# A change to a kernel

A Trainium2 kernel in Tile for eight cores. Each change is traced through the code before it is run; then its result is given, and at the end why.

## The inputs

From the reference program:

~~~python
kernel_name = 'mk_conv_preact_d2_conv_nchw512_f38dea'
~~~

The reference program's inputs, by name, type and shape, before any split over the cores:

~~~text
x: bfloat16 [8, 512, 32, 32]
L0_conv_Wq: bfloat16 [512, 512]
L0_conv_bq: bfloat16 [512]
L0_conv_Wk: bfloat16 [512, 512]
L0_conv_bk: bfloat16 [512]
L0_conv_Wv: bfloat16 [512, 512]
L0_conv_bv: bfloat16 [512]
L1_conv_weight: bfloat16 [512, 512, 3, 3]
L1_conv_bias: bfloat16 [512]
L1_conv_mask_weight: bfloat16 [512]
L1_conv_filter: bfloat16 [512, 1]
~~~

## The kernel

This version passes the check below.

~~~python
import concourse.bass as bass
import concourse.tile as tile
from concourse import mybir
from concourse.kernels.custom_comms.operand import get_peer_info
from concourse.libnrt import PhysicalAddress, logical_to_physical_core_id
F32 = mybir.dt.float32
BF16 = mybir.dt.bfloat16
ALU = mybir.AluOpType
ACT = mybir.ActivationFunctionType
AX = mybir.AxisListType
def input_shard_spec():
    return {
        "x": (("core_a", "core_b", "hbm"), None, None, None),
        "L1_conv_weight": ("hbm", ("core_a", "core_b"), None, None),
    }
def kernel(tc, ins, outs):
    nc = tc.nc
    out = outs[0]
    x = ins["x"]
    PE, DVE, SC, GP = nc.tensor, nc.vector, nc.scalar, nc.gpsimd
    with (
        tc.sbuf_pool(name="const", bufs=1) as cp,
        tc.sbuf_pool(name="big", bufs=1) as bp,
        tc.sbuf_pool(name="work", bufs=2) as wp,
                tc.psum_pool(name="ps_g", bufs=1) as ps_g,
    ):
        xb = bp.tile([128, 4, 1024], BF16, tag="xb", name="xb")
        xv = x.rearrange("o (t p) h w -> p (o t) (h w)", p=128)
        for ct in range(4):
            nc.sync.dma_start(out=xb[:, ct, :], in_=xv[:, ct, :])
        wnat = bp.tile([128, 3, 4, 512], BF16, tag="wnat", name="wnat")
        WI = {"Wk": 0, "Wq": 1, "Wv": 2}
        def load_w(n):
            nc.sync.dma_start(out=wnat[:, WI[n]], in_=ins["L0_conv_" + n].rearrange("(t p) i -> p t i", p=128))
        load_w("Wk")
        vecs = cp.tile([32, 128], BF16, name="vecs")
        GP.memset(vecs[:], 0.0)
        for i, n in enumerate(("L0_conv_bq", "L0_conv_bk", "L1_conv_bias", "L1_conv_mask_weight")):
            nc.scalar.dma_start(out=vecs[4 * i:4 * i + 4, :], in_=ins[n].rearrange("(t p) -> t p", p=128))
        nc.scalar.dma_start(out=vecs[16:20, :], in_=ins["L1_conv_filter"].rearrange("(t p) o -> t (p o)", p=128))
        load_w("Wq")
        load_w("Wv")
        bvb = cp.tile([128, 512], BF16, name="bvb")
        nc.sync.dma_start(out=bvb[:], in_=ins["L0_conv_bv"][:].partition_broadcast(128))
        wcn = bp.tile([128, 2, 128 * 9], BF16, tag="wcn", name="wcn")
        nc.sync.dma_start(out=wcn[:], in_=ins["L1_conv_weight"].rearrange("(t p) i a b -> p t (i a b)", p=128))
        ident = cp.tile([128, 128], BF16, name="ident")
        GP.memset(ident[:], 1.0)
        GP.affine_select(out=ident[:], in_=ident[:], compare_op=ALU.is_equal, fill=0.0, base=0,
                         pattern=[[-1, 128]], channel_multiplier=1)
        gm = cp.tile([128, 128], F32, name="gm")
        gmv = gm[:].rearrange("p (g i) -> p g i", i=16)
        GP.memset(gm[:], 1.0 / 16.0)
        GP.affine_select(out=gmv, in_=gmv, compare_op=ALU.is_ge, fill=0.0, base=0,
                         pattern=[[-16, 8], [0, 16]], channel_multiplier=1)
        GP.affine_select(out=gmv, in_=gmv, compare_op=ALU.is_ge, fill=0.0, base=15,
                         pattern=[[16, 8], [0, 16]], channel_multiplier=-1)
        nhalf = cp.tile([128, 4], F32, name="nhalf")
        GP.memset(nhalf[:], -0.5)
        V = bp.tile([128, 8, 8, 66], BF16, tag="V", name="V")
        GP.memset(V[:, :, :, 64:66], 1.0)
        ixi = cp.tile([128, 32], mybir.dt.int32, name="ixi")
        GP.iota(ixi[:], pattern=[[1, 32]], base=1, channel_multiplier=0)
        ix = cp.tile([128, 32], F32, name="ix")
        GP.tensor_copy(out=ix[:], in_=ixi[:])
        ixd = cp.tile([128, 2, 16], F32, name="ixd")
        GP.tensor_copy(out=ixd[:], in_=ix[:].rearrange("p (t q) -> p q t", q=2))
        W1 = cp.tile([128, 256], F32, name="W1")
        GP.tensor_copy(out=W1[:].rearrange("p (r w) -> p r w", w=32), in_=ix[:, None, :].to_broadcast([128, 8, 32]))
        W2 = cp.tile([128, 256], F32, name="W2")
        GP.tensor_copy(out=W2[:].rearrange("p (r w) -> p r w", w=32), in_=ix[:, 0:8, None].to_broadcast([128, 8, 32]))
        W3 = cp.tile([128, 4, 2], F32, name="W3")
        for k in range(4):
            GP.memset(W3[:, k, :], 1024.0 * k)
        me1 = cp.tile([128, 2, 4], F32, name="me1")
        acs = cp.tile([128, 2], F32, name="acs")
        x1 = bp.tile([128, 4, 1024], BF16, name="x1")
        scr = x1[:, 0, :]
        SC.activation(out=scr, in_=xb[:, 1, :], func=ACT.Identity, scale=1.0 / 1024.0, accum_out=me1[:, 0, 1:2])
        SC.activation(out=scr, in_=xb[:, 1, :], func=ACT.Square, scale=1.0 / 32.0, accum_out=me1[:, 1, 1:2])
        SC.activation(out=scr[:, 0:512], in_=xb[:, 3, 512:1024], func=ACT.Identity, scale=1.0 / 1024.0,
                      accum_out=acs[:, 0:1])
        SC.activation(out=scr[:, 0:512], in_=xb[:, 3, 512:1024], func=ACT.Square, scale=1.0 / 32.0,
                      accum_out=acs[:, 1:2])
        for ct in (0, 2):
            st = wp.tile([128, 2, 6], F32, tag="st1", name="st1")
            for h in range(2):
                DVE.bn_stats(out=st[:, h, :], in_=xb[:, ct, 512 * h:512 * h + 512])
            mv = wp.tile([128, 2], F32, tag="mv1", name="mv1")
            DVE.bn_aggr(out=mv[:], in_=st[:].rearrange("p a b -> p (a b)"))
            DVE.scalar_tensor_tensor(out=me1[:, 1, ct:ct + 1], in0=mv[:, 0:1], scalar=mv[:, 0:1], in1=mv[:, 1:2],
                                     op0=ALU.mult, op1=ALU.add)
            DVE.tensor_copy(out=me1[:, 0, ct:ct + 1], in_=mv[:, 0:1])
        st3 = wp.tile([128, 6], F32, tag="st3", bufs=1, name="st3")
        DVE.bn_stats(out=st3[:], in_=xb[:, 3, 0:512])
        mv3 = wp.tile([128, 2], F32, tag="mv3", bufs=1, name="mv3")
        DVE.bn_aggr(out=mv3[:], in_=st3[:])
        DVE.scalar_tensor_tensor(out=mv3[:, 1:2], in0=mv3[:, 0:1], scalar=mv3[:, 0:1], in1=mv3[:, 1:2],
                                 op0=ALU.mult, op1=ALU.add)
        DVE.scalar_tensor_tensor(out=me1[:, :, 3], in0=mv3[:], scalar=0.5, in1=acs[:], op0=ALU.mult, op1=ALU.add)
        gp1 = ps_g.tile([128, 2, 4], F32, tag="g", name="gp1")
        PE.matmul(gp1[:].rearrange("p a b -> p (a b)"), lhsT=gm[:], rhs=me1[:].rearrange("p a b -> p (a b)"),
                  start=True, stop=True)
        v1 = cp.tile([128, 4], F32, name="v1")
        DVE.tensor_copy(out=v1[:], in_=gp1[:, 0, :])
        DVE.tensor_tensor(out=v1[:], in0=v1[:], in1=gp1[:, 0, :], op=ALU.mult)
        DVE.tensor_tensor(out=v1[:], in0=gp1[:, 1, :], in1=v1[:], op=ALU.subtract)
        DVE.tensor_scalar(out=v1[:], in0=v1[:], scalar1=0.0, scalar2=1e-5, op0=ALU.max, op1=ALU.add)
        a1 = cp.tile([128, 4], F32, name="a1")
        GP.tensor_tensor(out=a1[:], in0=v1[:], in1=nhalf[:], op=ALU.pow)
        b1 = cp.tile([128, 4], F32, name="b1")
        DVE.scalar_tensor_tensor(out=b1[:], in0=gp1[:, 0, :], scalar=-1.0, in1=a1[:], op0=ALU.mult, op1=ALU.mult)
        tn = bp.tile([128, 4, 1024], BF16, tag="tn", name="tn")
        def norm1(hf):
            sl = slice(512 * hf, 512 * hf + 512)
            for ct in range(4):
                DVE.tensor_scalar(out=tn[:, ct, sl], in0=xb[:, ct, sl], scalar1=a1[:, ct:ct + 1],
                                  scalar2=b1[:, ct:ct + 1], op0=ALU.mult, op1=ALU.add)
        wTt = bp.tile([128, 3, 4, 512], BF16, tag="wT", name="wTt")
        wT = {n: wTt[:, i] for n, i in WI.items()}
        Kn = bp.tile([128, 4, 1024], BF16, tag="Kn", name="Kn")
        Ks = bp.tile([128, 4, 1024], BF16, tag="Ks", name="Ks")
        Q = bp.tile([128, 4, 1024], BF16, tag="Q", name="Q")
        Pt = bp.tile([128, 4, 1024], BF16, tag="Pt", name="Pt")
        rec = cp.tile([128, 4, 8, 2], F32, name="rec")
        wg = bp.tile([128, 8, 16 * 256], BF16, name="wg")
        Uloc = bp.tile([128, 4, 4, 256], BF16, tag="Ul", name="Uloc")
        wtmp = bp.tile([128, 8192], F32, tag="big32", name="wtmp")
        G = wtmp[:, 0:2304].rearrange("p (k o) -> p k o", o=256)
        with (
            tc.psum_pool(name="ps_s", bufs=2) as ps_s,
            tc.psum_pool(name="ps_m", bufs=1) as ps_m,
            tc.psum_pool(name="ps_o", bufs=2) as ps_o,
        ):
            turn = [0]
            def mt(shape, dt, name):
                turn[0] += 1
                if turn[0] % 2:
                    return ps_g.tile(shape, dt, tag="g", name=name)
                return ps_m.tile(shape, dt, tag="m", name=name)
            def transpose_w(n):
                for cp2 in range(2):
                    pt = ps_s.tile([128, 2, 1024], BF16, tag="s", name="pt")
                    for c in range(2):
                        ci = 2 * cp2 + c
                        for mo in range(4):
                            PE.transpose(pt[:, c, 128 * mo:128 * mo + 128], wnat[:, WI[n], mo, 128 * ci:128 * ci + 128],
                                         ident[:])
                    for c in range(2):
                        SC.copy(out=wT[n][:, 2 * cp2 + c, :], in_=pt[:, c, 0:512])
            def proj_chain(pm, n, mo, hf):
                for ci in range(4):
                    PE.matmul(pm, lhsT=wT[n][:, ci, 128 * mo:128 * mo + 128], rhs=tn[:, ci, 512 * hf:512 * hf + 512],
                              start=ci == 0, stop=ci == 3)
            def k_evac(pm, mo, hf):
                sl = slice(512 * hf, 512 * hf + 512)
                SC.activation(out=Kn[:, mo, sl], in_=pm, func=ACT.Identity, bias=bk[:, mo:mo + 1], scale=1.0)
                DVE.tensor_copy(out=Ks[64:128, mo, sl], in_=Kn[0:64, mo, sl])
                DVE.tensor_copy(out=Ks[0:64, mo, sl], in_=Kn[64:128, mo, sl])
            def q_evac(pm, mo, hf):
                DVE.tensor_scalar(out=Q[:, mo, 512 * hf:512 * hf + 512], in0=pm, scalar1=bq[:, mo:mo + 1], scalar2=None,
                                  op0=ALU.add)
            def k_proj2(hf, mp):
                pm = ps_s.tile([128, 2, 512], F32, tag="s", name="pmk")
                for i in range(2):
                    proj_chain(pm[:, i], "Wk", 2 * mp + i, hf)
                for i in range(2):
                    k_evac(pm[:, i], 2 * mp + i, hf)
            def k_proj(hf, mo):
                pm = mt([128, 512], F32, "pm")
                proj_chain(pm[:], "Wk", mo, hf)
                k_evac(pm[:], mo, hf)
            def q_proj(hf, mo):
                pm = mt([128, 512], F32, "pm")
                proj_chain(pm[:], "Wq", mo, hf)
                q_evac(pm[:], mo, hf)
            def v_proj(j):
                pm = mt([128, 512], F32, "pm")
                for ci in range(4):
                    PE.matmul(pm[:], lhsT=tn[:, ci, 128 * j:128 * j + 128], rhs=wT["Wv"][:, ci, :],
                              start=ci == 0, stop=ci == 3)
                DVE.tensor_tensor(out=V[:, j, :, 0:64], in0=pm[:].rearrange("p (h d) -> p h d", d=64),
                                  in1=bvb[:].rearrange("p (h d) -> p h d", d=64), op=ALU.add)
            wv = wcn[:].rearrange("p t (i k) -> p t i k", k=9)
            def conv_w_transpose(t0):
                if True:
                    n = min(4, 9 - t0)
                    pt = mt([128, 4, 256], BF16, "ptc")
                    for t in range(n):
                        for h in range(2):
                            PE.transpose(pt[:, t, 128 * h:128 * h + 128], wv[:, h, :, t0 + t], ident[:])
                    SC.activation(out=G[:, t0:t0 + n, :], in_=pt[:, 0:n, :], func=ACT.Copy, scale=0.25)
            def conv_w_transform():
                Gv = G.rearrange("p (y x) o -> p y x o", x=3)
                A = wtmp[:, 2304:5376].rearrange("p (a x o) -> p a x o", a=4, x=3)
                T = wtmp[:, 5376:6400].rearrange("p (a o) -> p a o", a=4)
                T3 = T[:, 0:3]
                GP.tensor_tensor(out=T3, in0=Gv[:, 0], in1=Gv[:, 2], op=ALU.add)
                GP.tensor_tensor(out=A[:, 1], in0=T3, in1=Gv[:, 1], op=ALU.add)
                GP.tensor_tensor(out=A[:, 2], in0=T3, in1=Gv[:, 1], op=ALU.subtract)
                GP.tensor_scalar(out=A[:, 0], in0=Gv[:, 0], scalar1=2.0, scalar2=1.0, op0=ALU.mult, op1=ALU.mult)
                GP.tensor_scalar(out=A[:, 3], in0=Gv[:, 2], scalar1=2.0, scalar2=1.0, op0=ALU.mult, op1=ALU.mult)
                GP.tensor_tensor(out=T, in0=A[:, :, 0], in1=A[:, :, 2], op=ALU.add)
                GP.tensor_tensor(out=Uloc[:, 1], in0=T, in1=A[:, :, 1], op=ALU.add)
                GP.tensor_tensor(out=Uloc[:, 2], in0=T, in1=A[:, :, 1], op=ALU.subtract)
                GP.tensor_scalar(out=Uloc[:, 0], in0=A[:, :, 0], scalar1=2.0, scalar2=1.0, op0=ALU.mult, op1=ALU.mult)
                GP.tensor_scalar(out=Uloc[:, 3], in0=A[:, :, 2], scalar1=2.0, scalar2=1.0, op0=ALU.mult, op1=ALU.mult)
                with tc.collective(replica_groups=[list(range(8))], shared_outs=[wg[:]], sems=1) as cc:
                    (recv,) = cc.sems
                    inc = cc.remote_dma_broadcast_einops(wg[:], Uloc[:].rearrange("p b a o -> p (b a o)"),
                                                         remote_sem=recv, repeat="R p f -> S p R f")
                    cc.wait_inc(recv, inc, acquire=[wg[:]])
            ots, stile = {}, {}
            def qk(u, t):
                ct, j = order[u]
                tk = slice(128 * j, 128 * j + 128)
                s = ps_s.tile([128, 2, 2, 2, 128], F32, tag="s", name="s")
                stile[u, t] = s
                for c in range(2):
                    for i in range(2):
                        for p in range(2):
                            rows = slice(64 * p, 64 * p + 64)
                            kk = Kn if i == p else Ks
                            PE.matmul(s[:, p, c, i, :], lhsT=kk[rows, 2 * t + c, tk], rhs=Q[rows, ct, tk],
                                      start=True, stop=True)
                SC.activation(out=Pt[:, (2 * u + t) % 4], in_=s[:].rearrange("p a b c d -> p (a b c d)"), func=ACT.Exp,
                              scale=0.125)
            def pv(u, t):
                ct, j = order[u]
                if u % 2 == 0 and t == 0:
                    ots[u // 2] = ps_o.tile([128, 260], F32, tag="o", name="ot")
                O = ots[u // 2][:, 130 * (u % 2):130 * (u % 2) + 130].rearrange("p (q d) -> p q d", d=65)
                P = Pt[:, (2 * u + t) % 4].rearrange("p (a b c d) -> p a b c d", a=2, b=2, c=2)
                for c in range(2):
                    for i in range(2):
                        for p in range(2):
                            first = t == 0 and c == 0 and i == 0 and p == 0
                            PE.matmul(O[:, p, :], lhsT=P[:, p, c, i, :], rhs=V[:, j, 4 * t + 2 * c + i, 0:65],
                                      start=first, stop=(t == 1 and c == 1 and i == 1), skip_group_check=True)
            ons = {}
            def pair_norm(k):
                ct, j = order[2 * k]
                O4 = ots[k][:].rearrange("p (q d) -> p q d", d=65)
                r = rec[:, ct, j:j + 2, :].rearrange("p a b -> p (a b)")
                DVE.reciprocal(out=r, in_=O4[:, :, 64])
                On = wp.tile([128, 4, 64], BF16, tag="On", name="On")
                DVE.tensor_tensor(out=On[:], in0=O4[:, :, 0:64], in1=r[:, :, None].to_broadcast([128, 4, 64]),
                                  op=ALU.mult)
                ons[k] = On
            def pair_back(k):
                ct, j = order[2 * k]
                pt = mt([128, 2, 128], BF16, "pto")
                for i in range(2):
                    PE.transpose(pt[:, i, :], ons[k][:].rearrange("p a b -> p (a b)")[:, 128 * i:128 * i + 128], ident[:])
                sl = slice(128 * j, 128 * j + 256)
                DVE.tensor_tensor(out=x1[:, ct, sl], in0=pt[:].rearrange("p a b -> p (a b)"), in1=xb[:, ct, sl],
                                  op=ALU.add)
                gn2_partial(ct, j // 2)
            st2, rc2 = {}, {}
            def gn2_partial(ct, k):
                if k == 0:
                    st2[ct] = wp.tile([128, 4, 6], F32, tag="st2", name="st2")
                    rc2[ct] = wp.tile([128, 256], F32, tag="rc2", name="rc2")
                xs = x1[:, ct, 256 * k:256 * k + 256]
                DVE.bn_stats(out=st2[ct][:, k, :], in_=xs)
                if k:
                    GP.tensor_tensor(out=rc2[ct][:], in0=rc2[ct][:] if k > 1 else x1[:, ct, 0:256], in1=xs, op=ALU.add)
            vp = ps_g.tile([128, 32], BF16, tag="g", name="vp")
            PE.transpose(vp[:, :], vecs[:, :], ident[0:32, 0:32])
            vec = cp.tile([128, 32], F32, name="vec")
            DVE.tensor_copy(out=vec[:], in_=vp[:])
            bq, bk, cb, mw, fl = (vec[:, 4 * i:4 * i + 4] for i in range(5))
            w2 = cp.tile([128, 4], F32, name="w2")
            GP.tensor_scalar(out=w2[:], in0=fl, scalar1=1.0, scalar2=2.0 / 31.0, op0=ALU.is_equal, op1=ALU.mult)
            GP.tensor_tensor(out=w2[:], in0=w2[:], in1=mw, op=ALU.mult)
            nw2 = cp.tile([128, 4], F32, name="nw2")
            GP.tensor_scalar(out=nw2[:], in0=w2[:], scalar1=-1.0, scalar2=None, op0=ALU.mult)
            transpose_w("Wk")
            transpose_w("Wq")
            norm1(0)
            k_proj2(0, 0)
            k_proj2(0, 1)
            q_proj(0, 0)
            transpose_w("Wv")
            v_proj(0)
            norm1(1)
            order = [(0, j) for j in range(4)] + [(1, j) for j in range(4)]
            order += [(0, j) for j in range(4, 8)] + [(1, j) for j in range(4, 8)]
            order += [(c, j) for c in (2, 3) for j in range(8)]
            fill = {
                0: [lambda: v_proj(1)], 1: [lambda: v_proj(2)], 2: [lambda: v_proj(3)], 3: [lambda: q_proj(0, 1)],
                4: [lambda: conv_w_transpose(0)], 5: [lambda: k_proj(1, 0)], 6: [lambda: conv_w_transpose(4)],
                7: [lambda: k_proj(1, 1)], 8: [lambda: conv_w_transpose(8), conv_w_transform],
                9: [lambda: k_proj(1, 2)], 11: [lambda: k_proj(1, 3)], 12: [lambda: q_proj(1, 0)],
                13: [lambda: v_proj(4)], 15: [lambda: v_proj(5)], 17: [lambda: v_proj(6)], 19: [lambda: v_proj(7)],
                21: [lambda: q_proj(1, 1)], 26: [lambda: q_proj(0, 2)], 32: [lambda: q_proj(1, 2)],
                40: [lambda: q_proj(0, 3)], 48: [lambda: q_proj(1, 3)],
            }
            Vw = None
            zr = None
            steps = {}
            for g, hs in ((0, (26, 28, 30, 32, 34, 36, 37)), (1, (35, 37, 39, 41, 43, 45, 46)),
                          (2, (51, 53, 55, 57, 59, 61, 62))):
                for h in hs:
                    steps.setdefault(h, []).append(g)
            def alloc_conv_in():
                nonlocal Vw, zr
                Vw = bp.tile([128, 4, 2, 16, 128], BF16, tag="big32", name="Vw")
                z = bp.tile([128, 6144], BF16, tag="wnat", name="zr")
                Z = z[:, 0:1152].rearrange("p (q r c) -> p q r c", q=2, c=18)
                R = z[:, 1152:3328].rearrange("p (b r c) -> p b r c", b=4, c=16)
                GP.memset(z[:, 0:3328], 0.0)
                y = z[:, 3328:4352].rearrange("p (q r c) -> p q r c", q=2, c=16)
                m = z[:, 4352:5376].rearrange("p (q r c) -> p q r c", q=2, c=16)
                zr = (Z, R, y, m)
            def gn2(ct):
                Z, R, y, m = zr
                last = ct == 3
                me = wp.tile([128, 2], F32, tag="me2", name="me2")
                DVE.bn_aggr(out=me[:], in_=st2[ct][:].rearrange("p a b -> p (a b)"))
                DVE.scalar_tensor_tensor(out=me[:, 1:2], in0=me[:, 0:1], scalar=me[:, 0:1], in1=me[:, 1:2],
                                         op0=ALU.mult, op1=ALU.add)
                yield
                gp = ps_g.tile([128, 2], F32, tag="g", name="gp2")
                PE.matmul(gp[:], lhsT=gm[:], rhs=me[:], start=True, stop=True)
                v = wp.tile([128, 1], F32, tag="v2", name="v2")
                DVE.tensor_scalar(out=v[:], in0=gp[:, 0:1], scalar1=gp[:, 0:1], scalar2=None, op0=ALU.mult)
                DVE.tensor_scalar(out=v[:], in0=v[:], scalar1=gp[:, 1:2], scalar2=0.0, op0=ALU.subtract, op1=ALU.min)
                DVE.tensor_scalar(out=v[:], in0=v[:], scalar1=-1.0, scalar2=1e-5, op0=ALU.mult, op1=ALU.add)
                a = wp.tile([128, 1], F32, tag="a2", name="a2")
                GP.tensor_tensor(out=a[:], in0=v[:], in1=nhalf[:, 0:1], op=ALU.pow)
                rc = rc2[ct]
                junk = wp.tile([128, 256], BF16, tag="junk", name="junk")
                mom = wp.tile([128, 4], F32, tag="mom", name="mom")
                DVE.scalar_tensor_tensor(out=junk[:], in0=rc[:], scalar=1.0, in1=W2[:], op0=ALU.mult, op1=ALU.mult,
                                         accum_out=mom[:, 0:1])
                DVE.scalar_tensor_tensor(out=junk[:], in0=rc[:], scalar=1.0, in1=W1[:], op0=ALU.mult, op1=ALU.mult,
                                         accum_out=mom[:, 1:2])
                DVE.scalar_tensor_tensor(out=junk[:, 0:8].rearrange("p (k e) -> p k e", e=2), in0=st2[ct][:, :, 1:5:3],
                                         scalar=1.0, in1=W3[:], op0=ALU.mult, op1=ALU.mult, accum_out=mom[:, 3:4])
                DVE.tensor_tensor(out=mom[:, 0:1], in0=mom[:, 0:1], in1=mom[:, 3:4], op=ALU.add)
                g169 = wp.tile([128, 1], F32, tag="g169", name="g169")
                DVE.tensor_scalar(out=g169[:], in0=gp[:, 0:1], scalar1=16896.0, scalar2=None, op0=ALU.mult)
                DVE.tensor_scalar(out=mom[:, 2:3], in0=me[:, 0:1], scalar1=gp[:, 0:1], scalar2=1024.0, op0=ALU.subtract,
                                  op1=ALU.mult)
                DVE.tensor_scalar(out=mom[:, 0:2], in0=mom[:, 0:2], scalar1=g169[:, 0:1], scalar2=None, op0=ALU.subtract)
                den = wp.tile([128, 1], F32, tag="den", name="den")
                DVE.tensor_scalar(out=den[:], in0=mom[:, 2:3], scalar1=a[:, 0:1], scalar2=1e-9, op0=ALU.mult, op1=ALU.max)
                DVE.reciprocal(out=den[:], in_=den[:])
                b = wp.tile([128, 1], F32, tag="b2", name="b2")
                DVE.scalar_tensor_tensor(out=b[:], in0=gp[:, 0:1], scalar=-1.0, in1=a[:], op0=ALU.mult, op1=ALU.mult)
                mu = wp.tile([128, 2], F32, tag="mu", name="mu")
                DVE.tensor_scalar(out=mu[:], in0=mom[:, 0:2], scalar1=a[:, 0:1], scalar2=den[:, 0:1], op0=ALU.mult,
                                  op1=ALU.mult)
                DVE.tensor_scalar(out=mu[:], in0=mu[:], scalar1=1.0, scalar2=32.0, op0=ALU.max, op1=ALU.min)
                DVE.tensor_scalar(out=mu[:], in0=mu[:], scalar1=12582912.0, scalar2=12582912.0, op0=ALU.add,
                                  op1=ALU.subtract)
                D = wp.tile([128, 2, 32], F32, tag="D", name="D")
                DVE.tensor_scalar(out=D[:, 0], in0=ix[:], scalar1=mu[:, 0:1], scalar2=None, op0=ALU.subtract)
                DVE.tensor_scalar(out=D[:, 1], in0=ixd[:].rearrange("p a b -> p (a b)"), scalar1=mu[:, 1:2], scalar2=None,
                                  op0=ALU.subtract)
                DVE.scalar_tensor_tensor(out=D[:], in0=D[:], scalar=-1.0, in1=D[:], op0=ALU.mult, op1=ALU.max)
                AB = wp.tile([128, 2, 32], BF16, tag="AB", name="AB")
                DVE.tensor_scalar(out=AB[:, 0], in0=D[:, 0], scalar1=nw2[:, ct:ct + 1], scalar2=1.0, op0=ALU.mult,
                                  op1=ALU.add)
                DVE.tensor_scalar(out=AB[:, 1], in0=D[:, 1], scalar1=w2[:, ct:ct + 1], scalar2=None, op0=ALU.mult)
                xv_ = x1[:, ct, :].rearrange("p (r t q) -> p q r t", q=2, t=16)
                if last:
                    SC.activation(out=y[:], in_=xv_, func=ACT.Identity, scale=a[:, 0:1], bias=b[:, 0:1])
                else:
                    GP.tensor_scalar(out=y[:], in0=xv_, scalar1=a[:, 0:1], scalar2=b[:, 0:1], op0=ALU.mult, op1=ALU.add)
                eng = DVE if last else GP
                yield
                ev, od = Z[:, 0], Z[:, 1]
                for r0, r1, hfs in (((0, 17, (0,)), (17, 32, (1,))) if last else ((0, 32, (0, 1)),)):
                    n = r1 - r0
                    eng.tensor_tensor(out=m[:, :, r0:r1],
                                      in0=AB[:, 0, r0:r1][:, None, :, None].to_broadcast([128, 2, n, 16]),
                                      in1=AB[:, 1].rearrange("p (q c) -> p q c", q=2)[:, :, None, :].to_broadcast([128, 2, n, 16]),
                                      op=ALU.subtract)
                    yy = y[:, :, r0:r1]
                    DVE.scalar_tensor_tensor(out=yy, in0=m[:, :, r0:r1], scalar=-1.0, in1=yy, op0=ALU.max, op1=ALU.mult)
                    DVE.tensor_scalar(out=Z[:, :, r0:r1, 1:17], in0=yy, scalar1=0.0, scalar2=None, op0=ALU.max)
                    yield
                    e, o = ev[:, r0:r1], od[:, r0:r1]
                    Rb = R[:, :, 1 + r0:1 + r1, :]
                    DVE.tensor_tensor(out=Rb[:, 0], in0=o[:, :, 0:16], in1=o[:, :, 1:17], op=ALU.subtract)
                    DVE.tensor_tensor(out=Rb[:, 1], in0=e[:, :, 1:17], in1=o[:, :, 1:17], op=ALU.add)
                    DVE.tensor_tensor(out=Rb[:, 2], in0=o[:, :, 1:17], in1=e[:, :, 1:17], op=ALU.subtract)
                    DVE.tensor_tensor(out=Rb[:, 3], in0=e[:, :, 1:17], in1=e[:, :, 2:18], op=ALU.subtract)
                    for hf in hfs:
                        yield
                        def rows(k):
                            return R[:, :, 16 * hf + k:16 * hf + k + 15:2, :]
                        vo = Vw[:, ct, hf].rearrange("p (b a) (r c) -> p a b r c", a=4, c=16)
                        DVE.tensor_tensor(out=vo[:, 0], in0=rows(0), in1=rows(2), op=ALU.subtract)
                        DVE.tensor_tensor(out=vo[:, 1], in0=rows(1), in1=rows(2), op=ALU.add)
                        DVE.tensor_tensor(out=vo[:, 2], in0=rows(2), in1=rows(1), op=ALU.subtract)
                        DVE.tensor_tensor(out=vo[:, 3], in0=rows(1), in1=rows(3), op=ALU.subtract)
                GP.tensor_scalar(out=x1[:, ct], in0=x1[:, ct], scalar1=1.0, scalar2=cb[:, ct:ct + 1], op0=ALU.mult, op1=ALU.add)
            with tc.manual_schedule(engines={mybir.EngineType.PE}):
                qk(0, 0)
                for h in range(64):
                    u, t = h // 2, h % 2
                    if h < 63:
                        qk((h + 1) // 2, (h + 1) % 2)
                    for f in fill.get(h, ()):
                        f()
                    pv(u, t)
                    if h == 22:
                        alloc_conv_in()
                        gens = [gn2(c) for c in range(4)]
                    if h % 4 == 3:
                        pair_norm(h // 4)
                    if h % 4 == 1 and h > 4:
                        pair_back(h // 4 - 1)
                    for g in steps.get(h, ()):
                        next(gens[g], None)
                pair_back(15)
        Mt = bp.tile([128, 2, 16, 128], BF16, tag="Kn", name="Mt")
        St = bp.tile([128, 4096], BF16, tag="Ks", name="St")
        wTt2 = bp.tile([128, 6144], BF16, tag="wT", name="ob")
        ob = wTt2[:, 0:4096].rearrange("p (t n) -> p t n", t=4)
        with tc.psum_pool(name="ps_c", bufs=7, reuse_waits="tile") as ps_c:
            pieces = [(mo, hf) for mo in range(4) for hf in range(2)]
            banks = {}
            def conv_mm(pc, b, cts):
                mo, hf = pieces[pc]
                if (pc, b) not in banks:
                    banks[pc, b] = ps_c.tile([128, 4, 128], F32, tag="c", name="pc")
                t = banks[pc, b]
                for ct in cts:
                    for a in range(4):
                        PE.matmul(t[:, a, :],
                                  lhsT=wg[:, 2 * ct + mo // 2, (4 * b + a) * 256 + 128 * (mo % 2):(4 * b + a) * 256 + 128 * (mo % 2) + 128],
                                  rhs=Vw[:, ct, hf, 4 * b + a, :], start=(ct == 0 and a == 0), stop=ct == 3,
                                  skip_group_check=True)
            def conv_evac(pc, b):
                SC.copy(out=Mt[:, pc % 2, 4 * b:4 * b + 4, :], in_=banks[pc, b][:])
            def conv_out(pc):
                mo, hf = pieces[pc]
                M = Mt[:, pc % 2].rearrange("p (b a) n -> p a b n", a=4)
                S = St[:, 0:1024].rearrange("p (d b n) -> p d b n", d=2, b=4)
                tt = St[:, 1024:1536].rearrange("p (b n) -> p b n", b=4)
                uu = St[:, 1536:2048].rearrange("p (b n) -> p b n", b=4)
                DVE.tensor_tensor(out=tt, in0=M[:, 1], in1=M[:, 2], op=ALU.add)
                DVE.tensor_tensor(out=S[:, 0], in0=tt, in1=M[:, 0], op=ALU.add)
                DVE.tensor_tensor(out=uu, in0=M[:, 1], in1=M[:, 2], op=ALU.subtract)
                DVE.tensor_tensor(out=S[:, 1], in0=uu, in1=M[:, 3], op=ALU.subtract)
                t2 = St[:, 2048:2304].rearrange("p (d n) -> p d n", d=2)
                u2 = St[:, 2304:2560].rearrange("p (d n) -> p d n", d=2)
                y2 = St[:, 2560:3072].rearrange("p (x d n) -> p x d n", x=2, d=2)
                DVE.tensor_tensor(out=t2, in0=S[:, :, 1], in1=S[:, :, 2], op=ALU.add)
                DVE.tensor_tensor(out=y2[:, 0], in0=t2, in1=S[:, :, 0], op=ALU.add)
                DVE.tensor_tensor(out=u2, in0=S[:, :, 1], in1=S[:, :, 2], op=ALU.subtract)
                DVE.tensor_tensor(out=y2[:, 1], in0=u2, in1=S[:, :, 3], op=ALU.subtract)
                sl = slice(512 * hf, 512 * hf + 512)
                for dx in range(2):
                    def img(t):
                        return t[:, mo, sl].rearrange("p (r d c x) -> p x d r c", d=2, c=16, x=2)[:, dx]
                    DVE.tensor_tensor(out=img(ob), in0=y2[:, dx].rearrange("p d (r c) -> p d r c", c=16), in1=img(x1),
                                      op=ALU.add)
            for _ in gens[3]:
                pass
            early = [(0, 0), (0, 1), (0, 2), (0, 3), (1, 0), (1, 1), (1, 2)]
            for pc, b in early:
                conv_mm(pc, b, (0, 1, 2))
            for pc in range(8):
                mo, hf = pieces[pc]
                for b in range(4):
                    conv_mm(pc, b, (3,) if (pc, b) in early else (0, 1, 2, 3))
                    conv_evac(pc, b)
                conv_out(pc)
            lands = [bp.tile([128, 4224 if tg == "V" else (6144 if tg == "wnat" else 4096)], BF16, tag=tg, name="land" + tg)
                     for tg in ("xb", "Q", "V", "Ul", "tn", "Pt", "wnat")]
            lands = [t[:, 0:4096].rearrange("p (r n) -> p r n", r=8) for t in lands]
            lw = bp.tile([128, 2, 1152], BF16, tag="wcn", name="landw")
            ov = out.rearrange("b (t p) h w -> p b t (h w)", p=128)
            parts = [(mo, 512 * hf, 512, lands[pc]) for pc, (mo, hf) in enumerate(pieces[:7])]
            parts += [(3, 512, 256, lw[:].rearrange("p a b -> p (a b)")[:, 0:2048].rearrange("p (r n) -> p r n", r=8)),
                      (3, 768, 256, wTt2[:, 4096:6144].rearrange("p (r n) -> p r n", r=8))]
            with tc.collective(replica_groups=[list(range(8))], shared_outs=[p[3] for p in parts], sems=len(parts)) as cc:
                for arm in tc.SwitchCoreId([mybir.EngineType.Pool, mybir.EngineType.SP]):
                    rank = arm.logical % 8
                    def peer(r):
                        phys = logical_to_physical_core_id(arm.logical - rank + r, arm.node_id_4)
                        return PhysicalAddress.from_phys(phys, node_id=arm.node_id_4)
                    if rank == 0:
                        cc.wait_entry_barrier(synchronizes=[p[3] for p in parts])
                        inc = sum(bin(get_peer_info(peer(r), arm.pa).peer_dma_mask).count("1") for r in range(1, 8))
                        for sem, (mo, c0, n, ld) in zip(cc.sems, parts):
                            cc.wait_inc(sem, inc, acquire=[ld[:, 1:8]])
                            nc.sync.dma_start(out=ov[:, 0, mo, c0:c0 + n], in_=ob[:, mo, c0:c0 + n])
                            nc.sync.dma_start(out=ov[:, 1:8, mo, c0:c0 + n], in_=ld[:, 1:8])
                    else:
                        info = get_peer_info(arm.pa, peer(0))
                        for sem, (mo, c0, n, ld) in zip(cc.sems, parts):
                            cc.remote_dma(ld[:, rank], ob[:, mo, c0:c0 + n], remote_sem=sem, pid=info.peer_pid,
                                          routing_id=info.peer_routing_id, dma_engine_mask=info.peer_dma_mask)
~~~

## The check

Each version is built for the chip and then run in the instruction-level simulator with its race detector on. The run must end, and the outputs must be finite and agree with the reference within bounds. A version can fail by a data race, a semaphore race, a deadlock, NaN or inf, wrong values, a read of memory that it has not written, or a refusal by the build. The simulator fills memory that was never written with NaN and refuses most reads of bytes that still belong to an earlier tile. Tile gives a tile its slot at its first write; tiles of one tag take their slots in the order in which the code first writes them, while other ready work may be reordered; a deadlock over slots is found when the kernel is built.

## Change 1, to the kernel above

~~~diff
--- before.py
+++ after.py
@@ -169,7 +169,10 @@
             def k_proj(hf, mo):
                 pm = mt([128, 512], F32, "pm")
                 proj_chain(pm[:], "Wk", mo, hf)
-                k_evac(pm[:], mo, hf)
+                sl = slice(512 * hf, 512 * hf + 512)
+                DVE.tensor_scalar(out=Kn[:, mo, sl], in0=pm[:], scalar1=bk[:, mo:mo + 1], scalar2=None, op0=ALU.add)
+                DVE.tensor_copy(out=Ks[64:128, mo, sl], in_=Kn[0:64, mo, sl])
+                DVE.tensor_copy(out=Ks[0:64, mo, sl], in_=Kn[64:128, mo, sl])
             def q_proj(hf, mo):
                 pm = mt([128, 512], F32, "pm")
                 proj_chain(pm[:], "Wq", mo, hf)
@@ -299,8 +302,8 @@
             Vw = None
             zr = None
             steps = {}
-            for g, hs in ((0, (26, 28, 30, 32, 34, 36, 37)), (1, (35, 37, 39, 41, 43, 45, 46)),
-                          (2, (51, 53, 55, 57, 59, 61, 62))):
+            for g, hs in ((0, (25, 26, 28, 29, 33, 34, 37, 38)), (1, (33, 36, 38, 41, 46, 47, 49, 50)),
+                          (2, (49, 51, 52, 53, 58, 59, 61, 62))):
                 for h in hs:
                     steps.setdefault(h, []).append(g)
             def alloc_conv_in():
@@ -323,12 +326,6 @@
                 yield
                 gp = ps_g.tile([128, 2], F32, tag="g", name="gp2")
                 PE.matmul(gp[:], lhsT=gm[:], rhs=me[:], start=True, stop=True)
-                v = wp.tile([128, 1], F32, tag="v2", name="v2")
-                DVE.tensor_scalar(out=v[:], in0=gp[:, 0:1], scalar1=gp[:, 0:1], scalar2=None, op0=ALU.mult)
-                DVE.tensor_scalar(out=v[:], in0=v[:], scalar1=gp[:, 1:2], scalar2=0.0, op0=ALU.subtract, op1=ALU.min)
-                DVE.tensor_scalar(out=v[:], in0=v[:], scalar1=-1.0, scalar2=1e-5, op0=ALU.mult, op1=ALU.add)
-                a = wp.tile([128, 1], F32, tag="a2", name="a2")
-                GP.tensor_tensor(out=a[:], in0=v[:], in1=nhalf[:, 0:1], op=ALU.pow)
                 rc = rc2[ct]
                 junk = wp.tile([128, 256], BF16, tag="junk", name="junk")
                 mom = wp.tile([128, 4], F32, tag="mom", name="mom")
@@ -338,12 +335,20 @@
                                          accum_out=mom[:, 1:2])
                 DVE.scalar_tensor_tensor(out=junk[:, 0:8].rearrange("p (k e) -> p k e", e=2), in0=st2[ct][:, :, 1:5:3],
                                          scalar=1.0, in1=W3[:], op0=ALU.mult, op1=ALU.mult, accum_out=mom[:, 3:4])
+                yield
+                v = wp.tile([128, 1], F32, tag="v2", name="v2")
+                DVE.tensor_scalar(out=v[:], in0=gp[:, 0:1], scalar1=gp[:, 0:1], scalar2=None, op0=ALU.mult)
+                DVE.tensor_scalar(out=v[:], in0=v[:], scalar1=gp[:, 1:2], scalar2=0.0, op0=ALU.subtract, op1=ALU.min)
+                DVE.tensor_scalar(out=v[:], in0=v[:], scalar1=-1.0, scalar2=1e-5, op0=ALU.mult, op1=ALU.add)
+                a = wp.tile([128, 1], F32, tag="a2", name="a2")
+                GP.tensor_tensor(out=a[:], in0=v[:], in1=nhalf[:, 0:1], op=ALU.pow)
                 DVE.tensor_tensor(out=mom[:, 0:1], in0=mom[:, 0:1], in1=mom[:, 3:4], op=ALU.add)
                 g169 = wp.tile([128, 1], F32, tag="g169", name="g169")
                 DVE.tensor_scalar(out=g169[:], in0=gp[:, 0:1], scalar1=16896.0, scalar2=None, op0=ALU.mult)
                 DVE.tensor_scalar(out=mom[:, 2:3], in0=me[:, 0:1], scalar1=gp[:, 0:1], scalar2=1024.0, op0=ALU.subtract,
                                   op1=ALU.mult)
                 DVE.tensor_scalar(out=mom[:, 0:2], in0=mom[:, 0:2], scalar1=g169[:, 0:1], scalar2=None, op0=ALU.subtract)
+                yield
                 den = wp.tile([128, 1], F32, tag="den", name="den")
                 DVE.tensor_scalar(out=den[:], in0=mom[:, 2:3], scalar1=a[:, 0:1], scalar2=1e-9, op0=ALU.mult, op1=ALU.max)
                 DVE.reciprocal(out=den[:], in_=den[:])
@@ -370,7 +375,6 @@
                 else:
                     GP.tensor_scalar(out=y[:], in0=xv_, scalar1=a[:, 0:1], scalar2=b[:, 0:1], op0=ALU.mult, op1=ALU.add)
                 eng = DVE if last else GP
-                yield
                 ev, od = Z[:, 0], Z[:, 1]
                 for r0, r1, hfs in (((0, 17, (0,)), (17, 32, (1,))) if last else ((0, 32, (0, 1)),)):
                     n = r1 - r0
@@ -379,26 +383,34 @@
                                       in1=AB[:, 1].rearrange("p (q c) -> p q c", q=2)[:, :, None, :].to_broadcast([128, 2, n, 16]),
                                       op=ALU.subtract)
                     yy = y[:, :, r0:r1]
-                    DVE.scalar_tensor_tensor(out=yy, in0=m[:, :, r0:r1], scalar=-1.0, in1=yy, op0=ALU.max, op1=ALU.mult)
+                    if last:
+                        DVE.scalar_tensor_tensor(out=yy, in0=m[:, :, r0:r1], scalar=-1.0, in1=yy, op0=ALU.max, op1=ALU.mult)
+                    else:
+                        GP.tensor_scalar(out=m[:], in0=m[:], scalar1=1e30, scalar2=-1.0, op0=ALU.min, op1=ALU.max)
+                        yield
+                        DVE.tensor_tensor(out=yy, in0=m[:], in1=yy, op=ALU.mult)
                     DVE.tensor_scalar(out=Z[:, :, r0:r1, 1:17], in0=yy, scalar1=0.0, scalar2=None, op0=ALU.max)
-                    yield
                     e, o = ev[:, r0:r1], od[:, r0:r1]
                     Rb = R[:, :, 1 + r0:1 + r1, :]
-                    DVE.tensor_tensor(out=Rb[:, 0], in0=o[:, :, 0:16], in1=o[:, :, 1:17], op=ALU.subtract)
+                    eng.tensor_tensor(out=Rb[:, 0], in0=o[:, :, 0:16], in1=o[:, :, 1:17], op=ALU.subtract)
+                    eng.tensor_tensor(out=Rb[:, 3], in0=e[:, :, 1:17], in1=e[:, :, 2:18], op=ALU.subtract)
+                    if not last:
+                        yield
                     DVE.tensor_tensor(out=Rb[:, 1], in0=e[:, :, 1:17], in1=o[:, :, 1:17], op=ALU.add)
                     DVE.tensor_tensor(out=Rb[:, 2], in0=o[:, :, 1:17], in1=e[:, :, 1:17], op=ALU.subtract)
-                    DVE.tensor_tensor(out=Rb[:, 3], in0=e[:, :, 1:17], in1=e[:, :, 2:18], op=ALU.subtract)
                     for hf in hfs:
                         yield
+                        e2 = GP if hf == 1 and not last else DVE
                         def rows(k):
                             return R[:, :, 16 * hf + k:16 * hf + k + 15:2, :]
                         vo = Vw[:, ct, hf].rearrange("p (b a) (r c) -> p a b r c", a=4, c=16)
                         DVE.tensor_tensor(out=vo[:, 0], in0=rows(0), in1=rows(2), op=ALU.subtract)
                         DVE.tensor_tensor(out=vo[:, 1], in0=rows(1), in1=rows(2), op=ALU.add)
-                        DVE.tensor_tensor(out=vo[:, 2], in0=rows(2), in1=rows(1), op=ALU.subtract)
-                        DVE.tensor_tensor(out=vo[:, 3], in0=rows(1), in1=rows(3), op=ALU.subtract)
+                        e2.tensor_tensor(out=vo[:, 2], in0=rows(2), in1=rows(1), op=ALU.subtract)
+                        e2.tensor_tensor(out=vo[:, 3], in0=rows(1), in1=rows(3), op=ALU.subtract)
+                yield
                 GP.tensor_scalar(out=x1[:, ct], in0=x1[:, ct], scalar1=1.0, scalar2=cb[:, ct:ct + 1], op0=ALU.mult, op1=ALU.add)
-            with tc.manual_schedule(engines={mybir.EngineType.PE}):
+            with tc.manual_schedule(engines={mybir.EngineType.PE, mybir.EngineType.DVE}):
                 qk(0, 0)
                 for h in range(64):
                     u, t = h // 2, h % 2
@@ -460,8 +472,9 @@
                         return t[:, mo, sl].rearrange("p (r d c x) -> p x d r c", d=2, c=16, x=2)[:, dx]
                     DVE.tensor_tensor(out=img(ob), in0=y2[:, dx].rearrange("p d (r c) -> p d r c", c=16), in1=img(x1),
                                       op=ALU.add)
-            for _ in gens[3]:
-                pass
+            for g in (3, 0, 1, 2):
+                for _ in gens[g]:
+                    pass
             early = [(0, 0), (0, 1), (0, 2), (0, 3), (1, 0), (1, 1), (1, 2)]
             for pc, b in early:
                 conv_mm(pc, b, (0, 1, 2))
~~~

### Trace

1. Hunks in diff order.
 - `k_proj`: the evacuation of `pm` into `Kn` moves from ScalarE to VectorE; the two half-swapping copies into `Ks` are written inline.
 - `steps`: eight trip numbers per generator instead of seven.
 - `gn2` head: `v` and `a` move below the three moment ops, after a new `yield`; another `yield` comes before `den`. These touch `gp` (PSUM tag "g"), `mom`, `me`, `st2`, `rc2`.
 - `gn2` middle: the `yield` before the mask is removed; for ct 0 to 2 the clamp of `m` goes to GpSimd, followed by a `yield`.
 - `gn2` R part: planes 0 and 3 go to `eng`, with a `yield` before planes 1 and 2.
 - `gn2` V part: planes 2 and 3 of half 1 go to GpSimd; a last `yield` comes before the `x1` bias.
 - `manual_schedule`: VectorE joins PE.
 - After the loop: generators 3, 0, 1, 2 are all drained.

2. `k_proj`. `in0=pm[:]` is one PSUM tensor input on VectorE, and `bk` is a [128,1] fp32 scalar from `vec`, written before the loop. `Kn[:, mo, sl]` is written before both copies read it. The operands are legal and the bytes match `k_evac`, which closes this hunk.

3. Stages of `gn2` for ct 0 to 2. s1 is bn_aggr; s2 is the `gp` matmul and moments; s3 is `v`, `a`, `g169` and the `mom` fixes; s4 runs from `den` through `b`, `AB`, `y`, `m` and the clamp; s5 is the product, Z, R0 and R3; s6 is R1 and R2; s7 is half 0; s8 is half 1; s9 is the `x1` bias. Eight trips run s1 to s8. s9 runs in `for g in (3, 0, 1, 2)`, before `conv_out` reads `img(x1)`. The count agrees.

4. Is `st2` complete at s1? `pair_back(k)` runs at h = 4k+5, before the steps of that trip. For ct 0 the last pair is 5, at h = 25, the same trip as s1 and earlier in it. For ct 1 it is pair 7 at h = 33; for ct 2, pair 11 at h = 49. Each s1 follows its last `bn_stats`.

5. Do the generators collide in the shared `Z, R, y, m`? Generator 0 takes s8 at h = 38 and generator 1 takes s4 at h = 41. Generator 1 takes s8 at 50 and generator 2 takes s4 at 53. Generator 3 starts after the loop. No overlap in code order, and Tile adds the waits between engines.

6. Slots of `st2` and `rc2`, two each. `st2[2]` is first written at h = 37, and `st2[0]` has its last read in s2 at h = 26. `st2[3]` is first written at h = 53, and `st2[1]` has its last read at h = 36. `me2` is last read in s3, at 28, 38 and 52, with two slots. These are free in time.

7. The `gp` tile is `ps_g.tile([128, 2], F32, tag="g", ...)`, and `ps_g` has `bufs=1`. Its reads are now spread out: s3 reads it for `v`, `g169` and `mom[:, 2:3]`, and s4 reads it in `DVE.scalar_tensor_tensor(out=b[:], in0=gp[:, 0:1], ...)`. Before the change every read sat in the same stage as the matmul. For generator 0, s2 is at h = 26, s3 at 28 and s4 at 29. Does anything else on PE write tag "g" in between?

8. `mt` hands out `ps_g` on odd turns and `ps_m` on even ones. Turns up to h = 26:
 - before the loop, `q_proj(0, 0)` and `v_proj(0)`: 2 calls;
 - fills at h = 0 to 9: 10 calls (`conv_w_transform` makes none);
 - fills at 11, 12, 13, 15, 17, 19, 21: 7 calls;
 - the fill at 26, `q_proj(0, 2)`: 1 call;
 - `pair_back(0)` to `pair_back(5)` at 5, 9, 13, 17, 21, 25: 6 calls.
 The total is 26. `k_proj2` and `transpose_w` take `ps_s`, and `vp` takes `ps_g` without a turn. The 26th call is even, so it takes "m", and its fill precedes s2 in that trip.

9. No fill falls at 27, 28 or 29. At h = 29, `h % 4 == 1` gives `pair_back(6)`, the 27th call, which is odd, so `pto` takes tag "g". In the loop body `pair_back` stands above `for g in steps.get(h, ())`, so it comes before s4 of generator 0.

10. The order on each engine. PE is in code order: the `gp` matmul at 26, then the transposes of `pair_back(6)` at 29. Those are the first write of `pto` and need the one "g" slot, so they wait until every reader of `gp` is done, `b` included. VectorE is now also in code order through `engines={mybir.EngineType.PE, mybir.EngineType.DVE}`: first the add of `pair_back(6)`, `in0=pt[:]...`, and later in the same trip `den` and `b`.

11. The cycle: the transposes of `pto` wait for the release of `gp`; that release waits for `b`; `b` stands behind the `pair_back(6)` add on VectorE; the add waits for the transposes. Can anything break it? A second slot would, but `bufs=1`. An earlier `b` would, but the manual order holds it. The Trainium skill's PSUM page states that VectorE queues are strict FIFO, so the queue cannot pass the add either. With only PE in the old set, VectorE would have been free to take `b` first.

12. A second place, generator 1: s2 at 36, s4 at 41. Turns go on as 28 (fill 32), 29 (`pair_back(7)`, h = 33), 30 (`pair_back(8)`, h = 37, "m") and 31 (`q_proj(0, 3)`, h = 40, "g"). The `q_proj` matmul waits for `gp`, while `q_evac` on VectorE precedes `b` at 41. This is the same cycle. Generator 2 has only `pair_back(12)` at h = 53 as call 36, "m", and is clear.

13. The remaining GpSimd work. `m`, `R`, `Z` and `Vw` are SBUF, so the rule that GpSimd cannot touch PSUM is not met. Planes 1 and 2 of R follow Z, and for ct 0 to 2 every Vw plane comes after all of R. `z[:, 0:3328]` covers R's edge rows by memset, and Z's pad columns too. Values are unchanged, since min with 1e30 does nothing here.

14. Weighing. Arithmetic, operands and the sharing of `zr` hold. The cycle over the single "g" slot at h = 29 depends on no timing, as both engines are held to code order. The forecast is a slot deadlock found when the kernel is built, before any data is compared.

Verdict before the run: it deadlocks (chance of passing: 4 in 100).

### Result

The version deadlocked.

~~~text
concourse.bass_interp.DeadlockException: Deadlock detected!
Tile pto_1114 (needed by I-1115, InstMatmult from kernel.py::257) is waiting for a slot of tag 'g' of pool 'ps_g' (bufs=1); all of that tag's slots are held by gp2_1038.
Tile landxb_2702 (needed by I-2710, InstRemoteDMABroadcastHostgenTriggerAnt from kernel.py::495) is waiting for a slot of tag 'xb' of pool 'big' (bufs=1); all of that tag's slots are held by xb_106.
Tile landQ_2703 (needed by I-2710, InstRemoteDMABroadcastHostgenTriggerAnt from kernel.py::495) is waiting for a slot of tag 'Q' of pool 'big' (bufs=1); all of that tag's slots are held by Q_194.
Tile landV_2704 (needed by I-2710, InstRemoteDMABroadcastHostgenTriggerAnt from kernel.py::495) is waiting for a slot of tag 'V' of pool 'big' (bufs=1); all of that tag's slots are held by V_135.
Tile landtn_2706 (needed by I-2710, InstRemoteDMABroadcastHostgenTriggerAnt from kernel.py::495) is waiting for a slot of tag 'tn' of pool 'big' (bufs=1); all of that tag's slots are held by tn_190.
Tile landPt_2707 (needed by I-2710, InstRemoteDMABroadcastHostgenTriggerAnt from kernel.py::495) is waiting for a slot of tag 'Pt' of pool 'big' (bufs=1); all of that tag's slots are held by Pt_195.
Tile landwnat_2708 (needed by I-2710, InstRemoteDMABroadcastHostgenTriggerAnt from kernel.py::495) is waiting for a slot of tag 'wnat' of pool 'big' (bufs=1); all of that tag's slots are held by zr_945.
Tile ob_1978 (needed by I-2710, InstRemoteDMABroadcastHostgenTriggerAnt from kernel.py::495) is waiting for a slot of tag 'wT' of pool 'big' (bufs=1); all of that tag's slots are held by wTt_191.
If the tiles on a line above must be live at the same time, raise bufs= for their tag or give some of them another tag.
Core 0, ins I-1116, InstMatmult from kernel.py::257 deadlocked waiting for instruction I-1115, InstMatmult from kernel.py::257 to start in instruction I-1116
[cut]
~~~

## Trying a fix

Steps 9 to 11 found it: pto_1114, needed by I-1115, wants the one slot of tag 'g' in ps_g that gp2_1038 holds; step 12 names the second place. The read of gp for b must come before the next pair_back or fill that takes "g".

~~~diff
--- before.py
+++ after.py
@@ -349,10 +349,10 @@
                                   op1=ALU.mult)
                 DVE.tensor_scalar(out=mom[:, 0:2], in0=mom[:, 0:2], scalar1=g169[:, 0:1], scalar2=None, op0=ALU.subtract)
+                b = wp.tile([128, 1], F32, tag="b2", name="b2")
+                DVE.scalar_tensor_tensor(out=b[:], in0=gp[:, 0:1], scalar=-1.0, in1=a[:], op0=ALU.mult, op1=ALU.mult)
                 yield
                 den = wp.tile([128, 1], F32, tag="den", name="den")
                 DVE.tensor_scalar(out=den[:], in0=mom[:, 2:3], scalar1=a[:, 0:1], scalar2=1e-9, op0=ALU.mult, op1=ALU.max)
                 DVE.reciprocal(out=den[:], in_=den[:])
-                b = wp.tile([128, 1], F32, tag="b2", name="b2")
-                DVE.scalar_tensor_tensor(out=b[:], in0=gp[:, 0:1], scalar=-1.0, in1=a[:], op0=ALU.mult, op1=ALU.mult)
                 mu = wp.tile([128, 2], F32, tag="mu", name="mu")
                 DVE.tensor_scalar(out=mu[:], in0=mom[:, 0:2], scalar1=a[:, 0:1], scalar2=den[:, 0:1], op0=ALU.mult,
~~~

With b in s3, gp lives over h = 26 to 28, 36 to 38 and 51 to 52. The only mt call inside is pair_back(8) at h = 37, call 30, which takes "m". The values stay the same, since a is already issued in s3. Tag "b2" has two slots and y is its last reader in s4. The remaining risk is a fault behind the deadlock, in the GpSimd work or the VectorE order. Chance of passing: 88 in 100.

The patched version passed the check.

The run confirms that ending the reads of `gp` in s3 cures the deadlock, and that the values agree with the reference; the patched version was not run on a chip. The stages stay at eight trips. What it gives up is the gap between the `pow` for `a` on GpSimd and its first VectorE reader: `b` now waits for `a` in s3. The same move mends generator 1, so no other place is left.

## Why change 1 failed

The rule comes from the code: `ps_g` has `bufs=1`, and a one-slot tile must have its last read, in the reading engine's pinned order, before any work there that needs the next tile of that tag. In the kernel before the change two things protected these lines: all reads of `gp` stood in the matmul's stage, and VectorE was not in the set of `manual_schedule`.

On a chip. The build stops while the instructions are being ordered, so no program exists and nothing reaches a chip.

The trace in hindsight. Steps 8 to 11 decided it. The recount agrees: 2 calls before the loop, 10 + 7 + 1 fills and 6 `pair_back` calls make 26.

Step 12's second place stands in the failing code, but no run showed it by itself. The patched version lacks it, since generator 1 now reads `gp` for the last time at h = 38, before the fill at h = 40. The arithmetic, the slots and the moved GpSimd work, held sound in steps 5, 6 and 13, remain in the patched version, which passed the check.

To carry over. When a change spreads the reads of a tile from a one-slot tag over later stages and also pins the reading engine to code order, count which tile takes that slot next, and check that the last read comes before, in that engine's order, any work that needs the next tile.
